# A change to a kernel

A Trainium2 kernel in raw Bass. Each change is traced through the code before it is run; then its result is given, and at the end why.

## The inputs

From the reference program:

~~~python
kernel_name = 'mk_prb_d1_jaxref_r8_79e585'
~~~

The reference program's inputs, by name, type and shape:

~~~text
L0_attn_X: float32 [2, 1024, 128]
L0_attn_Wq: float32 [16, 128, 128]
L0_attn_bq: float32 [16, 128]
L0_attn_Wk: float32 [16, 128, 128]
L0_attn_bk: float32 [16, 128]
L0_attn_Wv: float32 [16, 128, 64]
L0_attn_bv: float32 [16, 64]
L0_attn_Wo: float32 [1024, 128]
L0_attn_bo: float32 [128]
L0_attn_gamma: float32 [128]
L0_attn_beta: float32 [128]
L0_attn_lam: float32 []
L0_ffn_alpha: float32 []
L0_ffn_w_gate: float32 [128, 8]
L0_ffn_b_gate: float32 [8]
L0_ffn_W1m: float32 [128, 512]
L0_ffn_b1m: float32 [512]
L0_ffn_W2m: float32 [512, 128]
L0_ffn_b2m: float32 [128]
L0_ffn_W1e: float32 [8, 128, 512]
L0_ffn_b1e: float32 [8, 512]
L0_ffn_W2e: float32 [8, 512, 128]
L0_ffn_b2e: float32 [8, 128]
~~~

## The kernel

This version passes the check below. Parts that the changes do not touch are left out, as marked.

~~~python
from contextlib import ExitStack
import concourse.bass as bass
from concourse import mybir
F32 = mybir.dt.float32
F32R = mybir.dt.float32r
U32 = mybir.dt.uint32
ALU = mybir.AluOpType
ACT = mybir.ActivationFunctionType
AX = mybir.AxisListType
P = 128
B, S, E = 2, 1024, 128
H, D = 16, 64
TOK = B * S
NT = TOK // P
TB = S // P
IT = B * H
STEPS = IT * TB
QB = 4
KC = S // P
HID, NEXP, TOPK = 512, 8, 2
HC = HID // P
SETS = 1 + B * TOPK
LAG = 3
BANK = 512
UNITS = B * (1 + TOPK) * HC
SET_STEPS = 3 + 2 * SETS + 4 * B
OUT_LAG = 4
SQRT_AT = 5
BODY = 2 * TB
PROJ_AT = (2, 6)
SPLIT_W_AT = 7
W_COLS = 5 * D
LN_EPS = 1e-5
OUT_SCALE = 0.2
QK_SCALE = 0.125
def build(nc, X, Wq, bq, Wk, bk, Wv, bv, Wo, bo, gamma, beta, lam,
          alpha, w_gate, b_gate, W1m, b1m, W2m, b2m, W1e, b1e, W2e, b2e, out):
    v_scratch = nc.dram_tensor("v_scratch", (NT, P, H * D), F32, kind="Internal").ap()
    gate_scratch = nc.dram_tensor("gate_scratch", (1, B * TOPK), F32, kind="Internal").ap()
    with ExitStack() as ctx:
        def sb(name, cols, dt=F32):
            return ctx.enter_context(nc.sbuf_tensor(name, [P, cols], dt))
        def sem(name):
            return ctx.enter_context(nc.semaphore(name))
        x_all = sb("x_all", NT * E)
        x3 = x_all[:, :].rearrange("p (t e) -> p t e", e=E)
        xT_hi = sb("xT_hi", TOK, F32R)
        xT_lo = sb("xT_lo", TOK, F32R)
        y_acc = sb("y_acc", NT * E)
        y3 = y_acc[:, :].rearrange("p (t e) -> p t e", e=E)
        wo_dup = sb("wo_dup", H * E)
        wo3 = wo_dup[:, :].rearrange("p (h e) -> p h e", e=E)
        work = sb("work", 4096)
        pt = sb("pt", 8192)
        q_hi, q_lo = sb("q_hi", 2 * S, F32R), sb("q_lo", 2 * S, F32R)
        qx_hi, qx_lo = sb("qx_hi", 2 * S, F32R), sb("qx_lo", 2 * S, F32R)
        k_hi, k_lo = sb("k_hi", 2 * S, F32R), sb("k_lo", 2 * S, F32R)
        v_h = sb("v_h", 2 * KC * D)
        p_mix = sb("p_mix", 4 * S)
        o_t = sb("o_t", 2 * BANK)
        ident = sb("ident", P)
        w1_raw = sb("w1_raw", SETS * HID)
        w2 = sb("w2", SETS * HC * E)
        wqk_raw = sb("wqk_raw", W_COLS)
        wqk_hi = sb("wqk_hi", W_COLS, F32R)
        wqk_lo = sb("wqk_lo", W_COLS, F32R)
        qk_bias = sb("qk_bias", 6 * H)
        bq_in, bk_in, bkx_in = (qk_bias[:, i * H:(i + 1) * H] for i in range(3))
        bias_of = qk_bias[:, 3 * H:6 * H]
        b1_col = sb("b1_col", SETS * HC)
        b2_bc = sb("b2_bc", SETS * E)
        gb_bc = sb("gb_bc", 3 * E)
        small = sb("small", 256)
        top_idx = sb("top_idx", 8, U32)
        sum_x, mean_x, var_x = (small[:, i * NT:(i + 1) * NT] for i in range(3))
        std_x, rstd_x, tmp_x = (small[:, i * NT:(i + 1) * NT] for i in range(3, 6))
        rowsum = small[:, 96:100]
        mean_tok = small[:, 100:102]
# ... lines 79 to 95 left out
        bias_now = [small[:, 236 + 3 * i:239 + 3 * i] for i in range(2)]
        zero, eighth = small[:, 242:243], small[:, 243:244]
        e2_buf = work[:, :]
        pt4 = pt[:, :].rearrange("p (n c q) -> p n c q", n=2, c=KC)
# ... lines 100 to 110 left out
        ps = ctx.enter_context(nc.psum_tensor("ps", [P, 8 * BANK], F32))
        slot = [ps[:, i * S:(i + 1) * S] for i in range(3)]
        pt_ps = ps[:, 6 * BANK:7 * BANK]
        o_ps = ps[:, 7 * BANK:8 * BANK]
        x_loaded = [sem(f"x_loaded{b}") for b in range(B)]
        small_loaded, bias_loaded = sem("small_loaded"), sem("bias_loaded")
        wv_loaded, wo_loaded, experts_loaded = sem("wv_loaded"), sem("wo_loaded"), sem("experts_loaded")
        id_ready, ln_step, sqrt_done = sem("id_ready"), sem("ln_step"), sem("sqrt_done")
        xn_ready, xt_ps, xt_hi, xt_lo = sem("xn_ready"), sem("xt_ps"), sem("xt_hi"), sem("xt_lo")
        wv_split, v_mm, v_evac = sem("wv_split"), sem("v_mm"), sem("v_evac")
        v_stored = [sem(f"v_stored{i}") for i in range(TB)]
        route, route_mm, route_act = sem("route"), sem("route_mm"), sem("route_act")
        gates_out, gates_in, set_step = sem("gates_out"), sem("gates_in"), sem("set_step")
        bias_table, bias_ready = sem("bias_table"), sem("bias_ready")
        w_loaded, w_split, proj_mm = sem("w_loaded"), sem("w_split"), sem("proj_mm")
        hi_done, lo_done, q_crossed = sem("hi_done"), sem("lo_done"), sem("q_crossed")
        v_loaded = [sem(f"v_loaded{i}") for i in range(2)]
        s_ready, max_done, exp_done = sem("s_ready"), sem("max_done"), sem("exp_done")
        recip_done = sem("recip_done")
        scaled, mix_done = sem("scaled"), sem("mix_done")
        pt_ready, pt_evac = sem("pt_ready"), sem("pt_evac")
        pv_done, o_evac, y_mm, y_evac = sem("pv_done"), sem("o_evac"), sem("y_mm"), sem("y_evac")
        w1_split, h_mm = sem("w1_split"), sem("h_mm")
        h_done, out_mm, f_out = sem("h_done"), sem("out_mm"), sem("f_out")
        y_started, lny, lny_sqrt = sem("y_started"), sem("lny"), sem("lny_sqrt")
        stored = sem("stored")
        def after(eng, s, count):
            if not isinstance(count, int) or count > 0:
                eng.wait_ge(s, count)
        def now(g, k, lag=0):
            return not isinstance(g, int) or 0 <= g * BODY + k - lag < STEPS
        def attention(eng, step, lag, beside=None):
            for k in range(BODY):
                step(0, k)
            with eng.Fori(1, STEPS // BODY - 1) as g:
                for k in range(BODY):
                    step(g, k)
            for k in range(BODY):
                step(STEPS // BODY - 1, k)
            for k in range(lag):
                step(STEPS // BODY, k)
                if beside:
                    beside(k)
        TILES = []
        for k in range(BODY):
            TILES += [(k, 0), (k, 1)] + [(k, "proj")] * (k % TB in PROJ_AT)
        SLOT = {tile: n % 3 for n, tile in enumerate(TILES)}
        assert len(TILES) % 3 == 0
        def slot_free(g, tile):
            n = TILES.index(tile) - 3
            g, (k, what) = (g, TILES[n]) if n >= 0 else (g - 1, TILES[n])
            if isinstance(g, int) and (g < 0 or (what == "proj" and not now(g, k, -TB))):
                return None
            if what == "proj":
                return lo_done, 2 * (2 * g + k // TB) + 3 + PROJ_AT.index(k % TB)
            return exp_done, 2 * (g * BODY + k) + what + 1
        block = ctx.enter_context(nc.Block())
        @block.sync
        def _(sp):
            xv = X.rearrange("b (t p) e -> p (b t) e", p=P)
            for b in range(B):
                sp.dma_start(x3[:, b * TB:(b + 1) * TB, :], xv[:, b * TB:(b + 1) * TB, :]).then_inc(x_loaded[b], 16)
            sp.dma_start(wv_raw.rearrange("p (h d) -> p h d", h=H), Wv.rearrange("h e d -> e h d"))\
                .then_inc(wv_loaded, 16)
            sp.dma_start(bv_bc, bv.rearrange("h d -> (h d)").partition_broadcast(P)).then_inc(bias_loaded, 16)
            for i, v in enumerate((gamma, beta, bo)):
                sp.dma_start(gb_bc[:, i * E:(i + 1) * E], v.partition_broadcast(P)).then_inc(bias_loaded, 16)
            for half in range(2):
                sp.dma_start(wo3[half * D:(half + 1) * D, :, :], Wo.rearrange("(h d) e -> d h e", d=D))\
                    .then_inc(wo_loaded, 16)
            def load_set(s_, w1, b1, w2_, b2):
                sp.dma_start(w1r3[:, s_, :], w1).then_inc(experts_loaded, 16)
                sp.dma_start(w24[:, s_, :, :], w2_.rearrange("(c p) e -> p c e", p=P)).then_inc(experts_loaded, 16)
                sp.dma_start(b1_col[:, s_ * HC:(s_ + 1) * HC], b1).then_inc(experts_loaded, 16)
                sp.dma_start(b2_bc[:, s_ * E:(s_ + 1) * E], b2.partition_broadcast(P)).then_inc(experts_loaded, 16)
            sp.wait_ge(wv_split, 2)
            load_set(0, W1m, b1m, W2m, b2m)
            def cross_q(par):
                cols = slice(par * S, (par + 1) * S)
                for part, crossed in ((q_hi, qx_hi), (q_lo, qx_lo)):
                    for half in range(2):
                        sp.dma_start(crossed[half * D:(half + 1) * D, cols].bitcast(F32),
                                     part[(1 - half) * D:(2 - half) * D, cols].bitcast(F32)).then_inc(q_crossed, 16)
            def load_v(b, h, par):
                sp.dma_start(v_h[:, par * KC * D:(par + 1) * KC * D].rearrange("p (c d) -> p c d", d=D),
                             v_scratch.rearrange("(b c) p (h d) -> b h p c d", b=B, d=D)
                             [bass.ds(b, 1), bass.ds(h, 1), :, :, :].rearrange("o u p c d -> (o u p) c d"))\
                    .then_inc(v_loaded[par], 16)
            def load_w(h):
                for col, src, cols in ((0, Wk, P), (P, Wk, D), (P + D, Wq, P)):
                    sp.dma_start(wqk_raw[:, col:col + cols],
                                 src[bass.ds(h, 1), :, 0:cols].rearrange("o e c -> (o e) c")).then_inc(w_loaded, 16)
            sp.wait_ge(lo_done, 1)
            cross_q(0)
            sp.wait_ge(w_split, 3)
            load_w(1)
            for i in range(NT):
                sp.wait_ge(v_evac, 2 * i + 2)
                sp.dma_start(v_scratch[i, :, :], v_st[:, i % TB, :]).then_inc(v_stored[i % TB], 16)
            sp.wait_ge(w_split, 6)
            load_w(2)
            sp.wait_ge(route, 14)
            sp.dma_start(gate_scratch.rearrange("o (b k) -> (o b) k", b=B), gate_w).then_inc(gates_out, 16)
            for b in range(B):
                for c in range(TOPK):
                    e = sp.value_load(top_idx[b:b + 1, c:c + 1], min_val=0, max_val=NEXP - 1)
                    load_set(1 + TOPK * b + c, W1e[bass.ds(e, 1), :, :].rearrange("o a n -> (o a) n"),
                             b1e[bass.ds(e, 1), :, :].rearrange("o p c -> (o p) c"),
                             W2e[bass.ds(e, 1), :, :].rearrange("o n e -> (o n) e"),
                             b2e[bass.ds(e, 1), :].rearrange("o n -> (o n)"))
            sp.wait_ge(gates_out, 16)
            sp.dma_start(gates, gate_scratch.rearrange("o n -> (o n)").partition_broadcast(P))\
                .then_inc(gates_in, 16)
            for v in v_stored:
                sp.wait_ge(v, 16 * B)
            load_v(0, 0, 0)
            def prepare(b, n, par):
                h, next_h = n - b * H, (n + 2) % H if isinstance(n, int) else n + 2 - b * H
                sp.wait_ge(lo_done, 2 * n + 1)
                cross_q(par)
                after(sp, pv_done, 2 * n - 2)
                load_v(b, h, par)
                if isinstance(n, int) and n + 2 >= IT:
                    return
                sp.wait_ge(w_split, 3 * n + 6)
                load_w(next_h)
            prepare(0, 1, 1)
            for b in range(B):
                with sp.Fori(b * H // 2 + (b == 0), (b + 1) * H // 2 - 1) as g:
                    for par in range(2):
                        prepare(b, 2 * g + par, par)
                for par in range(2):
                    prepare(b, (b + 1) * H - 2 + par, par)
            ov = out.rearrange("b (t p) e -> p (b t) e", p=P)
            for i in range(NT // 4):
                sp.wait_ge(f_out, i + 1)
                sp.dma_start(ov[:, 4 * i:4 * i + 4, :], y3[:, 4 * i:4 * i + 4, :]).then_inc(stored, 16)
            sp.wait_ge(stored, 16 * NT // 4)
        @block.gpsimd
        def _(pool):
            pool.memset(ident[:, :], 0.0).then_inc(id_ready, 1)
            pool.wait_ge(id_ready, 1)
            pool.affine_select(out=ident[:, :], in_=ident[:, :], compare_op=ALU.not_equal, fill=1.0,
                               base=0, pattern=[[-1, P]], channel_multiplier=1).then_inc(id_ready, 1)
            pool.dma_start(wg, w_gate).then_inc(small_loaded, 16)
            pool.dma_start(bg_bc, b_gate.partition_broadcast(B)).then_inc(small_loaded, 16)
            pool.dma_start(lam_in, lam.partition_broadcast(P)).then_inc(small_loaded, 16)
            pool.dma_start(al_in, alpha.partition_broadcast(P)).then_inc(small_loaded, 16)
            pool.memset(zero, 0.0).then_inc(id_ready, 1)
            pool.memset(eighth, QK_SCALE).then_inc(id_ready, 1)
            pool.wait_ge(wv_loaded, 16)
            pool.tensor_copy(wv_hi, wv_raw).then_inc(wv_split, 1)
            pool.wait_ge(wv_split, 1)
            pool.tensor_tensor(wv_lo, wv_raw, wv_hi.bitcast(F32), ALU.subtract).then_inc(wv_split, 1)
            def split_w(n):
                pool.wait_ge(w_loaded, 48 * (n + 1))
                pool.tensor_tensor(wqk_raw[:, 3 * D:], wqk_raw[:, 3 * D:], eighth.to_broadcast([P, P]), ALU.mult)\
                    .then_inc(w_split, 1)
                after(pool, proj_mm, 2 * n)
                pool.wait_ge(w_split, 3 * n + 1)
                pool.tensor_tensor(wqk_hi[:, :], wqk_raw[:, :], zero.to_broadcast([P, W_COLS]), ALU.subtract)\
                    .then_inc(w_split, 1)
                pool.wait_ge(w_split, 3 * n + 2)
                pool.tensor_tensor(wqk_lo[:, :], wqk_raw[:, :], wqk_hi[:, :].bitcast(F32), ALU.subtract)\
                    .then_inc(w_split, 1)
            def start_y():
                pool.wait_ge(bias_loaded, 128)
                pool.tensor_copy(y3, gb_bc[:, 2 * E:3 * E].unsqueeze(1).to_broadcast([P, NT, E]))\
                    .then_inc(y_started, 1)
            bias = b2_bc[:, :].rearrange("p (s e) -> p s e", s=SETS)
            def set_weights():
                pool.wait_ge(gates_in, 16)
                pool.tensor_scalar(coef[:, 1:SETS], gates, a_rest, None, ALU.mult).then_inc(set_step, 1)
                pool.tensor_copy(coef[:, 0:1], a_mix).then_inc(set_step, 1)
                pool.wait_ge(set_step, 2)
                pool.tensor_scalar(gb_bc[:, 0:2 * E], gb_bc[:, 0:2 * E], OUT_SCALE, None, ALU.mult)\
                    .then_inc(set_step, 1)
                pool.wait_ge(experts_loaded, 64 * SETS)
                for s_ in range(SETS):
                    pool.tensor_scalar(bias[:, s_, :], bias[:, s_, :], coef[:, s_:s_ + 1], None, ALU.mult)\
                        .then_inc(set_step, 1)
            def add_biases(b):
                done = 3 + SETS + 4 * b
                first = bias[:, 1 + TOPK * b, :]
                for v in (bias[:, 2 + TOPK * b, :], bias[:, 0, :], gb_bc[:, E:2 * E]):
                    pool.wait_ge(set_step, done)
                    pool.tensor_tensor(first, first, v, ALU.add).then_inc(set_step, 1)
                    done += 1
                pool.wait_ge(set_step, done)
                xb = x3[:, b * TB:(b + 1) * TB, :]
                pool.tensor_tensor(xb, xb, first.unsqueeze(1).to_broadcast([P, TB, E]), ALU.add)\
                    .then_inc(set_step, 1)
            def scale_w2(s_):
                part = w2[:, s_ * HC * E:(s_ + 1) * HC * E]
                pool.tensor_scalar(part, part, coef[:, s_:s_ + 1], None, ALU.mult).then_inc(set_step, 1)
            pool.wait_ge(id_ready, 4)
            split_w(0)
            start_y()
            split_w(1)
            def step(g, k):
                n, km = g * BODY + k, (k - 1) % BODY
                if now(g, k, 1):
                    e1 = p_mix[:, km % 4 * S:(km % 4 + 1) * S]
                    e2 = e2_buf[:, km % 4 * S:(km % 4 + 1) * S]
                    pool.wait_ge(recip_done, 2 * n)
                    pool.tensor_scalar(e2, e2, l_inv[:, 2 * km + 1:2 * km + 2], l1_neg[:, km % 4:km % 4 + 1],
                                       ALU.mult, ALU.mult).then_inc(scaled, 1)
                    pool.wait_ge(scaled, n)
                    pool.tensor_tensor(e1, e1, e2, ALU.add).then_inc(mix_done, 1)
                if k % TB == SPLIT_W_AT and now(g, k, -2 * TB):
                    split_w(g * 2 + k // TB + 2)
                if isinstance(g, int) and g == 0:
                    if k == 6:
                        set_weights()
                    if 7 <= k < 7 + B:
                        add_biases(k - 7)
                    if 7 + B <= k < 7 + B + SETS:
                        scale_w2(k - 7 - B)
                s_ = k - TB - 1
                if isinstance(g, int) and g == STEPS // BODY - 1 and 0 <= s_ < SETS:
                    pool.wait_ge(s_ready, 2 * TB * (IT - 1))
                    pool.tensor_tensor(w1_hi[s_], w1r3[:, s_, :], zero.to_broadcast([P, HID]), ALU.subtract)\
                        .then_inc(w1_split, 1)
                    pool.wait_ge(w1_split, 2 * s_ + 1)
                    pool.tensor_tensor(w1_lo[s_], w1r3[:, s_, :], w1_hi[s_].bitcast(F32), ALU.subtract)\
                        .then_inc(w1_split, 1)
            for n in range(STEPS + 1):
                step(n // BODY, n % BODY)
        @block.tensor
        def _(pe):
            pe.wait_ge(id_ready, 2)
            def turn_x(b):
                pe.wait_ge(xn_ready, b + 1)
                for i in range(b * TB, (b + 1) * TB):
                    mm = pe.transpose(ps[:, i * P:(i + 1) * P], p_mix[:, i * E:(i + 1) * E], ident[:, :])
                    if i % 4 == 3:
                        mm.then_inc(xt_ps, 1)
            def proj(n, w, into):
                t0 = n // H * S
                pe.wait_ge(w_split, 3 * n + 3)
                for j, (wt, a) in enumerate(((wqk_hi, xT_hi), (wqk_lo, xT_hi), (wqk_hi, xT_lo))):
                    for half in range(2):
                        col = half * D if w else 3 * D
                        mm = pe.matmul(into[:, half * BANK:(half + 1) * BANK], wt[:, col:col + P],
                                       a[:, bass.ds(t0 + half * BANK, BANK)], start=j == 0, stop=j == 2)
                mm.then_inc(proj_mm, 1)
            turn_x(0)
            pe.wait_ge(xt_lo, 2)
            proj(0, 0, slot[0])
            proj(0, 1, slot[2])
            turn_x(1)
            pe.wait_ge(wv_split, 2)
            for i in range(NT):
                for hv in range(2):
                    u = 2 * i + hv
                    bank = 4 + (u + 2) % 4
                    if u == 2:
                        pe.wait_ge(lo_done, 2)
                    if u % 8 == 0:
                        pe.wait_ge(xt_lo, i // 4 + 1)
                    if u == 10:
                        pe.wait_ge(route, 2)
                        pe.wait_ge(small_loaded, 64)
                        pe.matmul(ps[0:B, 2 * BANK:2 * BANK + NEXP], mean_tok, wg, start=True, stop=True)\
                            .then_inc(route_mm, 1)
                    after(pe, v_evac, u - 3)
                    for j, (a, w) in enumerate(((xT_hi, wv_hi), (xT_lo, wv_hi), (xT_hi, wv_lo))):
                        mm = pe.matmul(ps[:, bank * BANK:(bank + 1) * BANK], a[:, i * P:(i + 1) * P],
                                       w[:, hv * BANK:(hv + 1) * BANK], start=j == 0, stop=j == 2)
                    mm.then_inc(v_mm, 1)
            pe.wait_ge(v_evac, 2 * NT)
            def scores(g, k, s):
# ... lines 383 to 386 left out
                q0, k0 = k // TB * S + (k % TB) * P, k // TB * S
                for t, (a, ax, b) in enumerate(((q_hi, qx_hi, k_hi), (q_lo, qx_lo, k_hi), (q_hi, qx_hi, k_lo))):
                    for half in range(2):
                        r = (s + half) % 2
                        rows = slice(r * D, (r + 1) * D)
                        mm = pe.matmul(slot[SLOT[tile]][:, half * BANK:(half + 1) * BANK],
                                       (ax if half else a)[rows, q0:q0 + P],
                                       b[rows, k0 + half * BANK:k0 + (half + 1) * BANK], start=t == 0, stop=t == 2)
                mm.then_inc(s_ready, 1)
            def turn(g, k, half):
                n = g * BODY + k - LAG
                if half == 0:
                    pe.wait_ge(mix_done, n + 1)
                after(pe, pt_evac, 2 * n + half)
                pe.nop(nofuse=True)
                rows = slice(half * D, (half + 1) * D)
                for c in range(KC):
                    col = (k - LAG) % 4 * S + c * P
                    mm = pe.transpose(pt_ps[:, c * D:(c + 1) * D], p_mix[rows, col:col + P], ident[rows, rows])
                mm.then_inc(pt_ready, 1)
            def pv(g, kb, c0):
                blk = g * (BODY // QB) + kb
                if c0 == 0:
                    pe.wait_ge(pt_evac, 2 * QB * (blk + 1))
                    after(pe, y_evac, blk)
                    if kb % 2 == 0:
                        pe.wait_ge(v_loaded[kb // 2], 16 * (g + 1))
                for c in (c0, c0 + 1):
                    half = c % 2
                    mm = pe.matmul(o_ps[half * D:(half + 1) * D, :], vh4[:, (kb // 2) % 2, c, :],
                                   pt4[:, kb % 2, c, :], start=c < 2, stop=c >= KC - 2,
                                   skip_group_check=True)
                if c0 == KC - 2:
                    mm.then_inc(pv_done, 1)
            def out_proj(g, kb):
                head = (g * 2 + kb // 2 - 1) % H
                pe.wait_ge(o_evac, g * (BODY // QB) + kb - 1)
                for t in range(QB):
                    col = (kb % 2) * BANK + t * P
                    mm = pe.matmul(o_ps[:, t * E:(t + 1) * E], o_t[:, col:col + P],
                                   wo_dup[:, bass.ds(head * E, E)], start=True, stop=True, skip_group_check=True)
                mm.then_inc(y_mm, 1)
            def step(g, k):
                kb, j = divmod(k, QB)
                if now(g, k):
                    if k % TB == 0:
                        pe.wait_ge(lo_done, 2 * (g * 2 + k // TB) + 2)
                        pe.wait_ge(q_crossed, 64 * (g * 2 + k // TB + 1))
                    scores(g, k, 0)
                    if j != 2:
                        scores(g, k, 1)
                if now(g, k, LAG):
                    turn(g, k, 0)
                if j == 2 and now(g, k):
                    scores(g, k, 1)
                back = 1 if j == 3 else 2
                if j in (3, 0) and now(g, k - j, back * QB):
                    pv(g, kb - back, 0 if j == 3 else 4)
                    pv(g, kb - back, 2 if j == 3 else 6)
                if j == 1 and now(g, k - j, 2 * QB):
                    out_proj(g, kb)
                if k % TB in PROJ_AT and now(g, k, -TB):
                    free = slot_free(g, (k, "proj"))
                    if free:
                        pe.wait_ge(*free)
                    proj(g * 2 + k // TB + 1, PROJ_AT.index(k % TB), slot[SLOT[k, "proj"]])
                if now(g, k, LAG):
                    turn(g, k, 1)
            def hidden_mm(u):
                b, i = divmod(u, (1 + TOPK) * HC)
                f, c = divmod(i, HC)
                set_ = 0 if f == 0 else TOPK * b + f
                after(pe, h_done, u - 2)
                for j, (w, a) in enumerate(((w1_hi, xT_hi), (w1_lo, xT_hi), (w1_hi, xT_lo))):
                    for half in range(2):
                        t0 = b * S + half * BANK
                        mm = pe.matmul(slot[u % 3][:, half * BANK:(half + 1) * BANK],
                                       w[set_][:, c * P:(c + 1) * P],
                                       a[:, t0:t0 + BANK], start=j == 0, stop=j == 2)
                mm.then_inc(h_mm, 1)
            def output_mm(u):
# ... lines 468 to 470 left out
                if i == 0:
                    after(pe, f_out, 2 * b)
                for t in range(TB):
                    out_ps = ps[:, 6 * BANK + t * E:6 * BANK + (t + 1) * E]
                    mm = pe.matmul(out_ps, hidden[u % 4][:, t * P:(t + 1) * P],
                                   w24[:, 0 if f == 0 else TOPK * b + f, c, :],
                                   start=i == 0 and t % 4 == 0, stop=i == (1 + TOPK) * HC - 1,
                                   skip_group_check=True)
                mm.then_inc(out_mm, 1)
            def start_hidden(k):
                if k == 1:
                    pe.wait_ge(exp_done, 2 * STEPS)
                    pe.wait_ge(w1_split, 2 * SETS)
                if 1 <= k <= OUT_LAG:
                    hidden_mm(k - 1)
# ... lines 486 to 488 left out
            for u in range(OUT_LAG, UNITS + OUT_LAG):
                if u < UNITS and u != switch + 1:
                    hidden_mm(u)
                if u == switch:
                    hidden_mm(u + 1)
                if u == OUT_LAG:
                    pe.wait_ge(y_evac, STEPS // QB)
                    pe.wait_ge(set_step, SET_STEPS)
                if u >= OUT_LAG:
                    output_mm(u - OUT_LAG)
        @block.scalar
        def _(act):
            act.dma_start(bq_in, bq).then_inc(bias_loaded, 16)
            act.dma_start(bk_in, bk).then_inc(bias_loaded, 16)
            for half in range(2):
                act.dma_start(bkx_in[half * D:(half + 1) * D, :], bk[(1 - half) * D:(2 - half) * D, :])\
                    .then_inc(bias_loaded, 16)
            for col, src, cols in ((0, Wk, P), (P, Wk, D), (P + D, Wq, P)):
                act.dma_start(wqk_raw[:, col:col + cols], src[0, :, 0:cols]).then_inc(w_loaded, 16)
            def high_x(i):
                act.wait_ge(xt_ps, i + 1)
                act.activation(xT_hi[:, i * BANK:(i + 1) * BANK], ps[:, i * BANK:(i + 1) * BANK], ACT.Copy,
                               accum_out=rowsum[:, i:i + 1]).then_inc(xt_hi, 1)
            for b in range(B):
                act.wait_ge(ln_step, 10 * b + 6)
                act.activation(std_x[:, b * TB:(b + 1) * TB], var_x[:, b * TB:(b + 1) * TB], ACT.Sqrt)\
                    .then_inc(sqrt_done, 1)
                if b == 0:
                    high_x(0)
                    high_x(1)
            act.wait_ge(bias_loaded, 128)
# ... lines 520 to 523 left out
            act.wait_ge(bias_table, 3)
            def next_bias(n, par):
                act.activation(bias_now[par], bias_of[:, bass.ds(n % H * 3, 3)], ACT.Copy).then_inc(bias_ready, 1)
            def high_part(n, par, w, tile):
                act.wait_ge(bias_ready, n + 1)
                act.wait_ge(proj_mm, 2 * n + 1 + w)
                if w == 0:
                    act.activation(q_hi[:, par * S:(par + 1) * S], tile, ACT.Identity, bias=bias_now[par][:, 0:1],
                                   scale=1.0).then_inc(hi_done, 1)
                else:
                    for half in range(2):
                        hi = act.activation(k_hi[:, par * S + half * BANK:par * S + (half + 1) * BANK],
                                            tile[:, half * BANK:(half + 1) * BANK], ACT.Identity,
                                            bias=bias_now[par][:, 1 + half:2 + half], scale=1.0)
                    hi.then_inc(hi_done, 1)
            next_bias(0, 0)
            high_part(0, 0, 0, slot[0])
            high_part(0, 0, 1, slot[2])
            high_x(2)
            high_x(3)
            act.wait_ge(route, 5)
            act.activation(prob, logit, ACT.Exp, bias=lg_max, scale=1.0, accum_out=lg_sum).then_inc(route_act, 1)
            def exps(g, k, s):
                n = g * BODY + k
                act.wait_ge(max_done, 2 * n + s + 1)
                if s == 0:
                    after(act, pt_ready, 2 * (n - 3))
                else:
                    after(act, mix_done, n - 3)
                m, l = (k % 2) * 2 + s, (k % 4) * 2 + s
                act.activation((p_mix, e2_buf)[s][:, k % 4 * S:(k % 4 + 1) * S], slot[SLOT[k, s]], ACT.Exp,
                               bias=neg_max[:, m:m + 1], scale=1.0, accum_out=l_sum[:, l:l + 1])\
                    .then_inc(exp_done, 1)
            def evac_pt(g, k, half):
                kb, j = divmod(k - LAG, QB)
                if half == 0 and isinstance(g, int) and g * BODY + k == LAG:
                    for v in v_stored:
                        act.wait_ge(v, 16 * B)
                if half == 0 and j == 0:
                    after(act, pv_done, g * (BODY // QB) + kb - 1)
                act.wait_ge(pt_ready, 2 * (g * BODY + k - LAG) + half + 1)
                act.activation(pt4[:, kb % 2, :, j * P + half * D:j * P + (half + 1) * D],
                               pt_ps.rearrange("p (c q) -> p c q", c=KC), ACT.Copy).then_inc(pt_evac, 1)
            def step(g, k):
                p = k - 1
                if p % TB in PROJ_AT and now(g, p, -TB):
                    high_part(g * 2 + p // TB + 1, (p // TB + 1) % 2, PROJ_AT.index(p % TB),
                              slot[SLOT[p, "proj"]])
                if now(g, k, LAG):
                    evac_pt(g, k, 0)
                if now(g, k):
                    exps(g, k, 0)
                if k % TB in PROJ_AT and now(g, k):
                    exps(g, k, 1)
                if now(g, k, LAG):
                    evac_pt(g, k, 1)
                if k % TB not in PROJ_AT and now(g, k):
                    exps(g, k, 1)
                n, par = g * 2 + k // TB + 1, (k // TB + 1) % 2
                if k % TB == 0 and now(g, k, -TB):
                    next_bias(n, par)
            def gelu(u):
                if u == SQRT_AT:
                    act.wait_ge(lny, 10)
                    act.activation(std_x, var_x, ACT.Sqrt).then_inc(lny_sqrt, 1)
                b, i = divmod(u, (1 + TOPK) * HC)
                f, c = divmod(i, HC)
                col = (0 if f == 0 else TOPK * b + f) * HC + c
                act.wait_ge(h_mm, u + 1)
                after(act, out_mm, u - 3)
                act.activation(hidden[u % 4], slot[u % 3], ACT.Gelu_apprx_tanh, bias=b1_col[:, col:col + 1],
                               scale=1.0).then_inc(h_done, 1)
            def start_gelu(k):
                if k == 2:
                    act.wait_ge(set_step, SET_STEPS)
                if 2 <= k <= 4:
                    gelu(k - 2)
# ... lines 601 to 604 left out
        def _(dve):
            xn3 = p_mix[:, 0:2 * S].rearrange("p (t e) -> p t e", e=E)
            sq3 = work[:, 0:S].rearrange("p (t e) -> p t e", e=E)
            def inv_std(t, s, base):
                dve.reciprocal(rstd_x[:, t], std_x[:, t]).then_inc(s, 1)
                dve.wait_ge(s, base + 1)
                dve.tensor_tensor(tmp_x[:, t], rstd_x[:, t], rstd_x[:, t], ALU.mult).then_inc(s, 1)
                dve.wait_ge(s, base + 2)
                dve.scalar_tensor_tensor(out=tmp_x[:, t], in0=tmp_x[:, t], scalar=-0.5, in1=var_x[:, t],
                                         op0=ALU.mult, op1=ALU.mult).then_inc(s, 1)
                dve.wait_ge(s, base + 3)
                dve.scalar_tensor_tensor(out=rstd_x[:, t], in0=tmp_x[:, t], scalar=1.5, in1=rstd_x[:, t],
                                         op0=ALU.add, op1=ALU.mult).then_inc(s, 1)
            def low_x(i):
                dve.wait_ge(xt_hi, i + 1)
                dve.tensor_tensor(xT_lo[:, i * BANK:(i + 1) * BANK], ps[:, i * BANK:(i + 1) * BANK],
                                  xT_hi[:, i * BANK:(i + 1) * BANK].bitcast(F32), ALU.subtract).then_inc(xt_lo, 1)
            for b in range(B):
                t = slice(b * TB, (b + 1) * TB)
# ... lines 624 to 626 left out
                dve.wait_ge(ln_step, o + 1)
                dve.tensor_scalar(mean_x[:, t], sum_x[:, t], 1.0 / E, None, ALU.mult).then_inc(ln_step, 1)
                dve.wait_ge(ln_step, o + 2)
                dve.tensor_tensor(xn3[:, t, :], x3[:, t, :],
                                  mean_x[:, t].unsqueeze(2).to_broadcast([P, TB, E]), ALU.subtract)\
                    .then_inc(ln_step, 1)
                dve.wait_ge(ln_step, o + 3)
                dve.tensor_tensor(sq3, xn3[:, t, :], xn3[:, t, :], ALU.mult).then_inc(ln_step, 1)
                dve.wait_ge(ln_step, o + 4)
                dve.tensor_reduce(sum_x[:, t], sq3, AX.X, ALU.add).then_inc(ln_step, 1)
# ... lines 637 to 645 left out
                dve.tensor_tensor(xn3[:, t, :], xn3[:, t, :],
                                  rstd_x[:, t].unsqueeze(2).to_broadcast([P, TB, E]), ALU.mult)\
                    .then_inc(xn_ready, 1)
            def low_part(n, par, w, tile):
                dve.wait_ge(hi_done, 2 * n + 1 + w)
                if w == 0:
# ... lines 652 to 655 left out
                else:
                    for half in range(2):
                        cols = slice(par * S + half * BANK, par * S + (half + 1) * BANK)
                        lo = dve.scalar_tensor_tensor(out=k_lo[:, cols], in0=tile[:, half * BANK:(half + 1) * BANK],
                                                      scalar=bias_now[par][:, 1 + half:2 + half],
                                                      in1=k_hi[:, cols].bitcast(F32), op0=ALU.add, op1=ALU.subtract)
                    lo.then_inc(lo_done, 1)
            def evac_v(first, end):
                for u in range(first, end):
                    i, hv = divmod(u, 2)
                    bank = 4 + (u + 2) % 4
                    dve.wait_ge(v_mm, u + 1)
                    if hv == 0:
                        after(dve, v_stored[i % TB], 16 * (i // TB))
                    dve.tensor_tensor(v_st[:, i % TB, hv * BANK:(hv + 1) * BANK],
                                      ps[:, bank * BANK:(bank + 1) * BANK],
                                      bv_bc[:, hv * BANK:(hv + 1) * BANK], ALU.add).then_inc(v_evac, 1)
# ... lines 673 to 677 left out
            dve.wait_ge(route, 1)
            dve.tensor_scalar(mean_tok, mean_tok, 1.0 / S, None, ALU.mult).then_inc(route, 1)
            dve.wait_ge(bias_loaded, 128)
            evac_v(0, 8)
# ... lines 682 to 689 left out
            dve.wait_ge(route, 6)
            dve.tensor_scalar(prob, prob, lg_sum, None, ALU.mult).then_inc(route, 1)
            dve.wait_ge(route, 7)
            dve.max(top8, prob).then_inc(route, 1)
# ... lines 694 to 698 left out
            dve.wait_ge(route, 11)
            dve.tensor_scalar(gate_w, top8[:, 0:TOPK], lg_sum, None, ALU.mult).then_inc(route, 1)
            dve.tensor_scalar(lam_neg, lam_in, -1.0, None, ALU.mult).then_inc(route, 1)
            dve.tensor_scalar(a_rest, a_mix, -1.0, 1.0, ALU.mult, ALU.add).then_inc(route, 1)
            evac_v(16, 2 * NT)
            def row_max(g, k, s):
                m = (k % 2) * 2 + s
                dve.wait_ge(s_ready, 2 * (g * BODY + k) + s + 1)
                dve.tensor_reduce(neg_max[:, m:m + 1], slot[SLOT[k, s]], AX.X, ALU.max, negate=True)\
                    .then_inc(max_done, 1)
            def add_y(g, kb):
                if isinstance(g, int) and g == 0 and kb == 2:
                    dve.wait_ge(y_started, 1)
                dve.wait_ge(y_mm, g * (BODY // QB) + kb - 1)
                tile0 = (g * 2 + kb // 2 - 1) // H * TB + (kb % 2) * QB
                for t in range(QB):
                    tile = y_acc[:, bass.ds((tile0 + t) * E, E)]
                    r1 = (((kb - 2) * QB + t) % BODY) * 2
                    add = dve.scalar_tensor_tensor(out=tile, in0=o_ps[:, t * E:(t + 1) * E],
                                                   scalar=l_inv[:, r1:r1 + 1], in1=tile,
                                                   op0=ALU.mult, op1=ALU.add)
                add.then_inc(y_evac, 1)
            def step(g, k):
                kb, j = divmod(k, QB)
                m, km = g * BODY + k - 1, (k - 1) % BODY
                l, r, e = (km % 4) * 2, km * 2, km % 4
                def inv_sums():
                    dve.wait_ge(exp_done, 2 * m + 2)
                    after(dve, scaled, m - 3)
                    dve.reciprocal(l_inv[:, r:r + 2], l_sum[:, l:l + 2]).then_inc(recip_done, 1)
                    dve.tensor_scalar(l1_neg[:, e:e + 1], l_sum[:, l:l + 1], lam_neg, None, ALU.mult)\
                        .then_inc(recip_done, 1)
                if j == 3 and now(g, k, 1):
                    inv_sums()
                if now(g, k):
                    row_max(g, k, 0)
                if j == 2 and now(g, k, 1):
                    inv_sums()
                p = k - 1
                if p % TB in PROJ_AT and now(g, p, -TB):
                    low_part(g * 2 + p // TB + 1, (p // TB + 1) % 2, PROJ_AT.index(p % TB),
                             slot[SLOT[p, "proj"]])
                if now(g, k):
                    row_max(g, k, 1)
                if j < 2 and now(g, k, 1):
                    inv_sums()
                if j == 0 and now(g, k - j, 2 * QB):
                    dve.wait_ge(pv_done, g * (BODY // QB) + kb - 1)
                    dve.tensor_copy(o_t[:, (kb % 2) * BANK:(kb % 2 + 1) * BANK], o_ps).then_inc(o_evac, 1)
                if j == 1 and now(g, k - j, 2 * QB):
                    add_y(g, kb)
            def norm_y(part):
                half = part % 2
                tiles = slice(half * TB, (half + 1) * TB)
                yb = y3[:, tiles, :]
                def over_tokens(v):
                    return v[:, tiles].unsqueeze(2).to_broadcast([P, TB, E])
                if part in (0, 1):
                    dve.wait_ge(y_evac, STEPS // QB)
                    dve.tensor_reduce(sum_x[:, tiles], yb, AX.X, ALU.add).then_inc(lny, 1)
                    if half:
                        dve.wait_ge(lny, 2)
                        dve.tensor_scalar(mean_x, sum_x, 1.0 / E, None, ALU.mult).then_inc(lny, 1)
                elif part in (2, 3):
                    dve.wait_ge(lny, 3)
                    dve.tensor_tensor(yb, yb, over_tokens(mean_x), ALU.subtract).then_inc(lny, 1)
                elif part in (4, 5):
                    dve.wait_ge(lny, 4 + half)
                    dve.tensor_tensor(y_sq[:, tiles, :], yb, yb, ALU.mult).then_inc(lny, 1)
                elif part in (6, 7):
                    dve.wait_ge(lny, 6 + half)
                    dve.tensor_reduce(sum_x[:, tiles], y_sq[:, tiles, :], AX.X, ALU.add).then_inc(lny, 1)
                    if half:
                        dve.wait_ge(lny, 9)
                        dve.tensor_scalar(var_x, sum_x, 1.0 / E, LN_EPS, ALU.mult, ALU.add).then_inc(lny, 1)
            def finish_y(part):
                if part == 0:
                    dve.wait_ge(lny_sqrt, 1)
                    inv_std(slice(0, NT), lny, 10)
                elif part <= 3 * B:
                    b, what = divmod(part - 1, 3)
                    tiles = slice(b * TB, (b + 1) * TB)
                    yb = y3[:, tiles, :]
                    other = (rstd_x[:, tiles].unsqueeze(2).to_broadcast([P, TB, E]),
                             gb_bc[:, 0:E].unsqueeze(1).to_broadcast([P, TB, E]), x3[:, tiles, :])[what]
                    dve.wait_ge(lny, 13 + part)
                    dve.tensor_tensor(yb, yb, other, (ALU.mult, ALU.mult, ALU.add)[what]).then_inc(lny, 1)
            def sum_up(b):
                dve.wait_ge(lny, 17 + 3 * b)
                dve.wait_ge(out_mm, (b + 1) * UNITS // B)
                for quad in range(2):
                    bank = ps[:, (6 + quad) * BANK:(7 + quad) * BANK]
                    part = y_acc[:, (2 * b + quad) * BANK:(2 * b + quad + 1) * BANK]
                    dve.tensor_tensor(part, part, bank, ALU.add).then_inc(f_out, 1)
            attention(dve, step, QB + 3)
            for part in range(9):
# ... lines 795 to 799 left out
_INS = ["L0_attn_X", "L0_attn_Wq", "L0_attn_bq", "L0_attn_Wk", "L0_attn_bk", "L0_attn_Wv", "L0_attn_bv",
# ... lines 801 to 803 left out
def kernel(**inputs):
# ... lines 805 to 809 left out
    for name in _INS:
# ... lines 811 to 817 left out
        args.append(nc.dram_tensor(f"in_{name}", a.shape, mybir.dt.from_np(a.dtype), kind="ExternalInput").ap())
    args.append(nc.dram_tensor("out", (B, S, E), F32, kind="ExternalOutput").ap())
# ... lines 820 to 823 left out
~~~

## The check

Each version is built for the chip and then run in the instruction-level simulator with its race detector on. The run must end, and the outputs must be finite and agree with the reference within bounds. A version can fail by a data race, a semaphore race, a deadlock, NaN or inf, wrong values, a read of memory that it has not written, or a refusal by the build. The simulator fills memory that was never written with NaN and refuses most reads of bytes that still belong to an earlier tile.

## Change 1, to the kernel above

~~~diff
--- before.py
+++ after.py
@@ -30,12 +30,14 @@
 PROJ_AT = (2, 6)
 SPLIT_W_AT = 7
 W_COLS = 5 * D
+NW = 2
 LN_EPS = 1e-5
 OUT_SCALE = 0.2
 QK_SCALE = 0.125
 def build(nc, X, Wq, bq, Wk, bk, Wv, bv, Wo, bo, gamma, beta, lam,
           alpha, w_gate, b_gate, W1m, b1m, W2m, b2m, W1e, b1e, W2e, b2e, out):
     v_scratch = nc.dram_tensor("v_scratch", (NT, P, H * D), F32, kind="Internal").ap()
+    w_scratch = nc.dram_tensor("w_scratch", (2 * H, P, W_COLS), F32, kind="Internal").ap()
     gate_scratch = nc.dram_tensor("gate_scratch", (1, B * TOPK), F32, kind="Internal").ap()
     with ExitStack() as ctx:
         def sb(name, cols, dt=F32):
@@ -61,9 +63,9 @@
         ident = sb("ident", P)
         w1_raw = sb("w1_raw", SETS * HID)
         w2 = sb("w2", SETS * HC * E)
-        wqk_raw = sb("wqk_raw", W_COLS)
-        wqk_hi = sb("wqk_hi", W_COLS, F32R)
-        wqk_lo = sb("wqk_lo", W_COLS, F32R)
+        wqk_raw = sb("wqk_raw", 2 * W_COLS)
+        wqk_hi = sb("wqk_hi", NW * W_COLS, F32R)
+        wqk_lo = sb("wqk_lo", NW * W_COLS, F32R)
         qk_bias = sb("qk_bias", 6 * H)
         bq_in, bk_in, bkx_in = (qk_bias[:, i * H:(i + 1) * H] for i in range(3))
         bias_of = qk_bias[:, 3 * H:6 * H]
@@ -123,6 +125,7 @@
         gates_out, gates_in, set_step = sem("gates_out"), sem("gates_in"), sem("set_step")
         bias_table, bias_ready = sem("bias_table"), sem("bias_ready")
         w_loaded, w_split, proj_mm = sem("w_loaded"), sem("w_split"), sem("proj_mm")
+        w_ready, w_stored = sem("w_ready"), sem("w_stored")
         hi_done, lo_done, q_crossed = sem("hi_done"), sem("lo_done"), sem("q_crossed")
         v_loaded = [sem(f"v_loaded{i}") for i in range(2)]
         s_ready, max_done, exp_done = sem("s_ready"), sem("max_done"), sem("exp_done")
@@ -164,6 +167,10 @@
             if what == "proj":
                 return lo_done, 2 * (2 * g + k // TB) + 3 + PROJ_AT.index(k % TB)
             return exp_done, 2 * (g * BODY + k) + what + 1
+        def raw_w(n, c0, c1):
+            return wqk_raw[:, n % 2 * W_COLS + c0:n % 2 * W_COLS + c1]
+        def w_of(part, n):
+            return part[:, n % NW * W_COLS:(n % NW + 1) * W_COLS]
         block = ctx.enter_context(nc.Block())
         @block.sync
         def _(sp):
@@ -196,19 +203,26 @@
                              v_scratch.rearrange("(b c) p (h d) -> b h p c d", b=B, d=D)
                              [bass.ds(b, 1), bass.ds(h, 1), :, :, :].rearrange("o u p c d -> (o u p) c d"))\
                     .then_inc(v_loaded[par], 16)
-            def load_w(h):
+            def load_w(n):
+                sp.wait_ge(w_ready, 32 * (n - 1))
                 for col, src, cols in ((0, Wk, P), (P, Wk, D), (P + D, Wq, P)):
-                    sp.dma_start(wqk_raw[:, col:col + cols],
-                                 src[bass.ds(h, 1), :, 0:cols].rearrange("o e c -> (o e) c")).then_inc(w_loaded, 16)
+                    sp.dma_start(raw_w(n, col, col + cols), src[n, :, 0:cols]).then_inc(w_loaded, 16)
+            def store_w(n):
+                sp.wait_ge(w_ready, 32 * (n + 1))
+                for i, part in enumerate((wqk_hi, wqk_lo)):
+                    sp.dma_start(w_scratch[2 * n + i, :, :], w_of(part, n).bitcast(F32)).then_inc(w_stored, 16)
+            def reload_w(n):
+                for i, part in enumerate((wqk_hi, wqk_lo)):
+                    sp.dma_start(w_of(part, n).bitcast(F32), w_scratch[2 * (n - H) + i, :, :]).then_inc(w_ready, 16)
             sp.wait_ge(lo_done, 1)
             cross_q(0)
-            sp.wait_ge(w_split, 3)
             load_w(1)
             for i in range(NT):
                 sp.wait_ge(v_evac, 2 * i + 2)
                 sp.dma_start(v_scratch[i, :, :], v_st[:, i % TB, :]).then_inc(v_stored[i % TB], 16)
-            sp.wait_ge(w_split, 6)
-            load_w(2)
+                if i % 2 and i // 2 < NW:
+                    store_w(i // 2)
+                    load_w(i // 2 + 2)
             sp.wait_ge(route, 14)
             sp.dma_start(gate_scratch.rearrange("o (b k) -> (o b) k", b=B), gate_w).then_inc(gates_out, 16)
             for b in range(B):
@@ -224,23 +238,21 @@
             for v in v_stored:
                 sp.wait_ge(v, 16 * B)
             load_v(0, 0, 0)
-            def prepare(b, n, par):
-                h, next_h = n - b * H, (n + 2) % H if isinstance(n, int) else n + 2 - b * H
+            def prepare(n):
+                par = n % 2
                 sp.wait_ge(lo_done, 2 * n + 1)
                 cross_q(par)
                 after(sp, pv_done, 2 * n - 2)
-                load_v(b, h, par)
-                if isinstance(n, int) and n + 2 >= IT:
-                    return
-                sp.wait_ge(w_split, 3 * n + 6)
-                load_w(next_h)
-            prepare(0, 1, 1)
-            for b in range(B):
-                with sp.Fori(b * H // 2 + (b == 0), (b + 1) * H // 2 - 1) as g:
-                    for par in range(2):
-                        prepare(b, 2 * g + par, par)
-                for par in range(2):
-                    prepare(b, (b + 1) * H - 2 + par, par)
+                load_v(n // H, n % H, par)
+                if NW <= n + NW - 1 < H:
+                    store_w(n + NW - 1)
+                if n + NW + 1 < H:
+                    load_w(n + NW + 1)
+                if H <= n + 2 < IT:
+                    sp.wait_ge(w_stored, 32 * H)
+                    reload_w(n + 2)
+            for n in range(1, IT):
+                prepare(n)
             ov = out.rearrange("b (t p) e -> p (b t) e", p=P)
             for i in range(NT // 4):
                 sp.wait_ge(f_out, i + 1)
@@ -263,16 +275,16 @@
             pool.wait_ge(wv_split, 1)
             pool.tensor_tensor(wv_lo, wv_raw, wv_hi.bitcast(F32), ALU.subtract).then_inc(wv_split, 1)
             def split_w(n):
+                hi, lo = w_of(wqk_hi, n), w_of(wqk_lo, n)
                 pool.wait_ge(w_loaded, 48 * (n + 1))
-                pool.tensor_tensor(wqk_raw[:, 3 * D:], wqk_raw[:, 3 * D:], eighth.to_broadcast([P, P]), ALU.mult)\
+                pool.tensor_tensor(raw_w(n, 3 * D, W_COLS), raw_w(n, 3 * D, W_COLS), eighth.to_broadcast([P, P]), ALU.mult)\
                     .then_inc(w_split, 1)
-                after(pool, proj_mm, 2 * n)
-                pool.wait_ge(w_split, 3 * n + 1)
-                pool.tensor_tensor(wqk_hi[:, :], wqk_raw[:, :], zero.to_broadcast([P, W_COLS]), ALU.subtract)\
+                after(pool, proj_mm, 2 * (n - NW) + 2)
+                pool.wait_ge(w_split, 2 * n + 1)
+                pool.tensor_tensor(hi, raw_w(n, 0, W_COLS), zero.to_broadcast([P, W_COLS]), ALU.subtract)\
                     .then_inc(w_split, 1)
-                pool.wait_ge(w_split, 3 * n + 2)
-                pool.tensor_tensor(wqk_lo[:, :], wqk_raw[:, :], wqk_hi[:, :].bitcast(F32), ALU.subtract)\
-                    .then_inc(w_split, 1)
+                pool.wait_ge(w_split, 2 * n + 2)
+                pool.tensor_tensor(lo, raw_w(n, 0, W_COLS), hi.bitcast(F32), ALU.subtract).then_inc(w_ready, 32)
             def start_y():
                 pool.wait_ge(bias_loaded, 128)
                 pool.tensor_copy(y3, gb_bc[:, 2 * E:3 * E].unsqueeze(1).to_broadcast([P, NT, E]))\
@@ -306,7 +318,8 @@
             pool.wait_ge(id_ready, 4)
             split_w(0)
             start_y()
-            split_w(1)
+            for n in range(1, NW):
+                split_w(n)
             def step(g, k):
                 n, km = g * BODY + k, (k - 1) % BODY
                 if now(g, k, 1):
@@ -317,8 +330,8 @@
                                        ALU.mult, ALU.mult).then_inc(scaled, 1)
                     pool.wait_ge(scaled, n)
                     pool.tensor_tensor(e1, e1, e2, ALU.add).then_inc(mix_done, 1)
-                if k % TB == SPLIT_W_AT and now(g, k, -2 * TB):
-                    split_w(g * 2 + k // TB + 2)
+                if k % TB == SPLIT_W_AT and g * 2 + k // TB + NW < H:
+                    split_w(g * 2 + k // TB + NW)
                 if isinstance(g, int) and g == 0:
                     if k == 6:
                         set_weights()
@@ -345,19 +358,19 @@
                     mm = pe.transpose(ps[:, i * P:(i + 1) * P], p_mix[:, i * E:(i + 1) * E], ident[:, :])
                     if i % 4 == 3:
                         mm.then_inc(xt_ps, 1)
-            def proj(n, w, into):
+            def proj(n, par, w, into):
                 t0 = n // H * S
-                pe.wait_ge(w_split, 3 * n + 3)
+                pe.wait_ge(w_ready, 32 * n + 32)
                 for j, (wt, a) in enumerate(((wqk_hi, xT_hi), (wqk_lo, xT_hi), (wqk_hi, xT_lo))):
                     for half in range(2):
-                        col = half * D if w else 3 * D
+                        col = par * W_COLS + (half * D if w else 3 * D)
                         mm = pe.matmul(into[:, half * BANK:(half + 1) * BANK], wt[:, col:col + P],
                                        a[:, bass.ds(t0 + half * BANK, BANK)], start=j == 0, stop=j == 2)
                 mm.then_inc(proj_mm, 1)
             turn_x(0)
             pe.wait_ge(xt_lo, 2)
-            proj(0, 0, slot[0])
-            proj(0, 1, slot[2])
+            proj(0, 0, 0, slot[0])
+            proj(0, 0, 1, slot[2])
             turn_x(1)
             pe.wait_ge(wv_split, 2)
             for i in range(NT):
@@ -449,7 +462,7 @@
                     free = slot_free(g, (k, "proj"))
                     if free:
                         pe.wait_ge(*free)
-                    proj(g * 2 + k // TB + 1, PROJ_AT.index(k % TB), slot[SLOT[k, "proj"]])
+                    proj(g * 2 + k // TB + 1, (k // TB + 1) % 2, PROJ_AT.index(k % TB), slot[SLOT[k, "proj"]])
                 if now(g, k, LAG):
                     turn(g, k, 1)
             def hidden_mm(u):
@@ -504,7 +517,7 @@
                 act.dma_start(bkx_in[half * D:(half + 1) * D, :], bk[(1 - half) * D:(2 - half) * D, :])\
                     .then_inc(bias_loaded, 16)
             for col, src, cols in ((0, Wk, P), (P, Wk, D), (P + D, Wq, P)):
-                act.dma_start(wqk_raw[:, col:col + cols], src[0, :, 0:cols]).then_inc(w_loaded, 16)
+                act.dma_start(raw_w(0, col, col + cols), src[0, :, 0:cols]).then_inc(w_loaded, 16)
             def high_x(i):
                 act.wait_ge(xt_ps, i + 1)
                 act.activation(xT_hi[:, i * BANK:(i + 1) * BANK], ps[:, i * BANK:(i + 1) * BANK], ACT.Copy,
~~~

### Trace

1. The diff in order.
   - Constants: `NW = 2`, and a DRAM tensor `w_scratch` of (32, P, 320).
   - `wqk_raw`, `wqk_hi`, `wqk_lo` grow from 320 to 640 columns.
   - New semaphores `w_ready`, `w_stored`; helpers `raw_w`, `w_of`.
   - SP: `load_w(n)` waits on `w_ready`; new `store_w`, `reload_w`; the waits `w_split` 3, 6 and 3n+6 go; `prepare` is unrolled in Python over n = 1..31.
   - Pool: `split_w` uses halves, counts `w_split` by 2 per head, ends with `w_ready` +32, waits `proj_mm` 2(n-2)+2, and runs only for n < 16.
   - PE: `proj` takes `par` and waits `w_ready` 32n+32.
   - ACT: the first load goes into `raw_w(0, ...)`.

2. Space. The declared columns before the change come to 48572, or 194288 bytes a partition. The change adds 3 × 320 × 4 = 3840, giving 198128. The Trainium skill puts usable SBUF at about 208 KiB (212992 bytes), so more than 14 KB remains. Space closes.

3. Operands and counts. Columns are `par * W_COLS + 3 * D` + 128, at most 320 + 192 + 128 = 640, inside the tile. `w_of(part, n)` and `par = (k // TB + 1) % 2` agree for head 2g + k//TB + 1. In `split_w`, `w_split` gains 1 at the scale and 1 at the hi write, so 2n+1 and 2n+2 match; the lo write counts on `w_ready`. For n = 0: 1, 2, then 32. For n = 15: 31, 32, then 512. Pool runs `for n in range(STEPS + 1)`, so the new `if ... < H` compares Python integers. An engine increment of 32 is unusual, but no printed line shows a refusal. PE waits stop at 32·31+32 = 1024, while `q_crossed` already reaches 64·32 = 2048.

4. Can the new order deadlock? `prepare(n)` waits in `store_w(n+1)` for `w_ready` 32(n+2), from `split_w(n+1)` at head n-1, step 7. That split needs `load_w(n+1)`, issued in `prepare(n-2)` or, for 2 and 3, in the store loop at i = 1 and i = 3. The Q crossing and V load of head n are issued before the blocking wait. For n = 14, `store_w(15)` needs 512, from Pool at head 13, step 7, which needs `load_w(15)` from `prepare(12)`. No cycle is found.

5. The raw loads share one counter, `w_loaded`, 48 per head. Does anything make load 2 wait for load 1? SP issues `load_w(1)` after `lo_done` 1, with wait `w_ready` 0. At i = 1 it passes `v_evac` 4, then `store_w(0)` waits `w_ready` 32, and `load_w(2)` waits 32·(2-1) = 32. That value is reached when `split_w(0)` ends. It says that raw half 0 is free, but nothing about load 1, which filled half 1.

6. The removed wait was `sp.wait_ge(w_split, 6)` before `load_w(2)`. It held load 2 until split 1 had finished, hence until load 1 had landed. Could `v_evac` 4 supply the same order? The V matmuls wait on `lo_done` 2, `xt_lo` and `wv_split` 2; none follows `split_w(1)` or `w_loaded` 96. So loads 1 and 2 may be in flight together.

7. Pool's wait in `split_w(1)` is `w_loaded` 96. Load 0 supplies 48, and load 1 should supply 48 more through three DMAs. With load 2's three DMAs outstanding, another 48 can arrive in pieces. The Trainium skill states that two DMAs in flight on one semaphore let a wait pass on the later one's early engine completions, and that the same issuing queue gives no completion order. So 96 can be met by a mixture, with part of head 1's raw weights not landed. This is a semaphore race, with first opportunity at i = 1 of the V store loop, before attention starts.

8. A later trip: `prepare(n)` issues `load_w(n+3)` after `w_ready` 32(n+2), meaning split n+1 is done. Load n+2 can still be outstanding, and `split_w(n+2)` waits 48(n+3). For n = 3, load 6 starts after split 4 while load 5 may be in flight, and the wait for 288 can take load 6's counts. The ambiguity is present throughout the first batch.

9. `store_w` and slot reuse. `store_w(0)` reads `w_of(wqk_hi, 0)` by DMA; `split_w(2)` overwrites the same half. Its waits are `w_loaded` 144, `proj_mm` 2 and the `w_split` counts. Load 2 is issued after the store is issued, but not after it completes. The only `w_stored` wait is for 32·16 = 512, first in `prepare(14)`. The overwrite is therefore not ordered after the store's read: a data race, though in time the store has many steps to finish. This pair meets at head 0, step 7, later than step 7's pair.

10. `reload_w`. `prepare(15)` waits `lo_done` 31, then `pv_done` 28, and calls `reload_w(17)` into half 1. `lo_done` 31 is `low_part(15)` with w = 0. `proj(15, ...)` with w = 1 still reads half 1 at head 14, step 6, whereas `pv_done` 28 comes at head 14, step 4, since the last c0 pairs of a block run at j = 0 two blocks on. So the reload has no wait covering the second projection and can overwrite head 15's K weights with head 1's. This is a further data race and may give wrong values.

11. `w_ready` for heads 16 on. `reload_w(16)` and `reload_w(17)` both add 32 to it; no wait sits between their issues that covers the first's completion. PE's wait 544 for head 16 can be met by the second reload's counts, the same fault as step 7. The handover from Pool to DMA does hold: reload 16 follows `w_stored` 512, which follows `store_w(15)` and `w_ready` 512.

12. Does the rest of the DMA traffic share this ambiguity? `x_loaded`, `v_loaded` and `v_stored` are split by slot; `bias_loaded`, `small_loaded` and `experts_loaded` have waits on their full totals; `cross_q(1)` follows `lo_done` 3, which follows PE's wait for `q_crossed` 64. Those counters stay unambiguous, unlike `w_loaded` after the change.

13. Ranking. The left-out parts of `low_part` and `scores` do not bear on these waits. The earliest fault is `w_loaded` 96 against loads 1 and 2, formed before the attention loop. The store/split race at head 0, step 7, and the reload/projection race near head 14 come later. The forecast is a semaphore race; the main uncertainty is whether the detector counts the unordered DMAs when timing keeps them apart, in which case the reload over the second projection would be reported as a data race.

Verdict before the run: it fails with a semaphore race (chance of passing: 4 in 100).

### Result

The version failed with a semaphore race.

~~~text
SemaphoreRace: SP (I-83) increments semaphore 133:w_loaded from 96 to 112 and is not ordered after Pool (I-624)'s wait for it >= 96, which can be met by SP (I-72) (incremented it to 64), SP (I-73) (incremented it to 80), SP (I-74) (incremented it to 96) and also by SP (I-73) (incremented it to 80), SP (I-74) (incremented it to 96) and this update: on hardware the wait may pass after either.
~~~

## Trying a fix

Step 7 found it: Pool (I-624) is split_w(1)'s wait for 96; I-72, I-73 and I-74 are load_w(1); I-83, raising w_loaded from 96 to 112, starts load_w(2). Counters per half are needed, also for w_ready (step 11), plus the waits steps 9 and 10 miss.

~~~diff
--- before.py
+++ after.py
@@ -125,6 +125,8 @@
         gates_out, gates_in, set_step = sem("gates_out"), sem("gates_in"), sem("set_step")
         bias_table, bias_ready = sem("bias_table"), sem("bias_ready")
-        w_loaded, w_split, proj_mm = sem("w_loaded"), sem("w_split"), sem("proj_mm")
-        w_ready, w_stored = sem("w_ready"), sem("w_stored")
+        w_split, proj_mm = sem("w_split"), sem("proj_mm")
+        w_loaded = [sem(f"w_loaded{i}") for i in range(2)]
+        w_ready = [sem(f"w_ready{i}") for i in range(2)]
+        w_stored = [sem(f"w_stored{i}") for i in range(2)]
         hi_done, lo_done, q_crossed = sem("hi_done"), sem("lo_done"), sem("q_crossed")
         v_loaded = [sem(f"v_loaded{i}") for i in range(2)]
@@ -205,14 +207,15 @@
                     .then_inc(v_loaded[par], 16)
             def load_w(n):
-                sp.wait_ge(w_ready, 32 * (n - 1))
+                after(sp, w_ready[n % 2], 32 * (n // 2))
                 for col, src, cols in ((0, Wk, P), (P, Wk, D), (P + D, Wq, P)):
-                    sp.dma_start(raw_w(n, col, col + cols), src[n, :, 0:cols]).then_inc(w_loaded, 16)
+                    sp.dma_start(raw_w(n, col, col + cols), src[n, :, 0:cols]).then_inc(w_loaded[n % 2], 16)
             def store_w(n):
-                sp.wait_ge(w_ready, 32 * (n + 1))
+                sp.wait_ge(w_ready[n % 2], 32 * (n // 2 + 1))
                 for i, part in enumerate((wqk_hi, wqk_lo)):
-                    sp.dma_start(w_scratch[2 * n + i, :, :], w_of(part, n).bitcast(F32)).then_inc(w_stored, 16)
+                    sp.dma_start(w_scratch[2 * n + i, :, :], w_of(part, n).bitcast(F32)).then_inc(w_stored[n % 2], 16)
             def reload_w(n):
                 for i, part in enumerate((wqk_hi, wqk_lo)):
-                    sp.dma_start(w_of(part, n).bitcast(F32), w_scratch[2 * (n - H) + i, :, :]).then_inc(w_ready, 16)
+                    sp.dma_start(w_of(part, n).bitcast(F32), w_scratch[2 * (n - H) + i, :, :])\
+                        .then_inc(w_ready[n % 2], 16)
             sp.wait_ge(lo_done, 1)
             cross_q(0)
@@ -250,5 +253,7 @@
                     load_w(n + NW + 1)
                 if H <= n + 2 < IT:
-                    sp.wait_ge(w_stored, 32 * H)
+                    for s in w_stored:
+                        sp.wait_ge(s, 16 * H)
+                    sp.wait_ge(proj_mm, 2 * n + 2)
                     reload_w(n + 2)
             for n in range(1, IT):
@@ -277,13 +282,15 @@
             def split_w(n):
                 hi, lo = w_of(wqk_hi, n), w_of(wqk_lo, n)
-                pool.wait_ge(w_loaded, 48 * (n + 1))
+                pool.wait_ge(w_loaded[n % 2], 48 * (n // 2 + 1))
                 pool.tensor_tensor(raw_w(n, 3 * D, W_COLS), raw_w(n, 3 * D, W_COLS), eighth.to_broadcast([P, P]), ALU.mult)\
                     .then_inc(w_split, 1)
                 after(pool, proj_mm, 2 * (n - NW) + 2)
+                after(pool, w_stored[n % 2], 32 * (n // 2))
                 pool.wait_ge(w_split, 2 * n + 1)
                 pool.tensor_tensor(hi, raw_w(n, 0, W_COLS), zero.to_broadcast([P, W_COLS]), ALU.subtract)\
                     .then_inc(w_split, 1)
                 pool.wait_ge(w_split, 2 * n + 2)
-                pool.tensor_tensor(lo, raw_w(n, 0, W_COLS), hi.bitcast(F32), ALU.subtract).then_inc(w_ready, 32)
+                pool.tensor_tensor(lo, raw_w(n, 0, W_COLS), hi.bitcast(F32), ALU.subtract)\
+                    .then_inc(w_ready[n % 2], 32)
             def start_y():
                 pool.wait_ge(bias_loaded, 128)
@@ -361,5 +368,5 @@
             def proj(n, par, w, into):
                 t0 = n // H * S
-                pe.wait_ge(w_ready, 32 * n + 32)
+                pe.wait_ge(w_ready[par], 16 * n + 32 - 16 * par)
                 for j, (wt, a) in enumerate(((wqk_hi, xT_hi), (wqk_lo, xT_hi), (wqk_hi, xT_lo))):
                     for half in range(2):
@@ -518,5 +525,5 @@
                     .then_inc(bias_loaded, 16)
             for col, src, cols in ((0, Wk, P), (P, Wk, D), (P + D, Wq, P)):
-                act.dma_start(raw_w(0, col, col + cols), src[0, :, 0:cols]).then_inc(w_loaded, 16)
+                act.dma_start(raw_w(0, col, col + cols), src[0, :, 0:cols]).then_inc(w_loaded[0], 16)
             def high_x(i):
                 act.wait_ge(xt_ps, i + 1)
~~~

Load n now follows split n-2 and its wait on the same counter. Reload n+2 follows both projections of head n, and each split follows the store from its half. PE waits for 16n+32-16par, which is 32 for heads 0 and 1 and 64 for heads 2 and 3. Each w_stored counter ends at 256. Three more semaphores and the new Pool and SP waits bring some risk, but no cycle appears. A dependency on a left-out alias remains possible. Chance of passing: 87 in 100.

The patched version passed the check.

The pass confirms the patched orders together in the simulator; it was not run on a chip. The split `w_loaded` cures the reported fault. The tries' cause counts step 9's wait as needed, but "the waits steps 9 and 10 miss" is true of step 10 only: `after(pool, w_stored[n % 2], 32 * (n // 2))` waits for the store to land, while the overwrite needs only the store's reads to be done, and load 2's full count on its own half already gives that. No hunk was tested alone.

## Why change 1 failed

The rule, in the check's message and on the Trainium skill's DMA page: DMAs in flight on one semaphore let a wait pass on the later one's increments. Before the change, `sp.wait_ge(w_split, 6)` kept load 2 behind `split_w(1)`. That page measured stale data from such sharing, so a chip would be at risk: Pool could split head 1 weights that have not landed (not run).

The trace in hindsight. The forecast of the trace was right. Steps 5 to 7 decided it: `w_ready` 32 says nothing of load 1, and 96 can be mixed.

Step 9 is false where it says "The overwrite is therefore not ordered after the store's read: a data race". Apart from the shared counter's fault, `split_w(2)` waits for load 2, issued later on the same SP queue over the same 16 engines (128 partitions each). Within one ring a later packet's write comes after an earlier packet's read, so load 2's full count puts the store's reads in the past. Step 13 repeats that race. Once `w_loaded` is split by half, the pair needs no further wait.

Step 10's reload fault follows from the code, and the patched version's `sp.wait_ge(proj_mm, 2 * n + 2)`, 32 at n = 15, closes it. Step 11's mixed 544 is closed by `w_ready[n % 2]`. The failing run stopped before either could show, and no run tested them apart.

To carry over. When a change double-buffers a DMA target and drops the wait that kept loads one at a time, check whether the next load on a shared counter is ordered after the consumer's wait, or after the earlier load's full count. Either order is safe; with neither, its increments may stand in for the earlier load's.
